# A change to a kernel

A Trainium2 kernel in raw Bass. Each change is traced through the code before it is run; then its result is given, and at the end why.

## The inputs

From the reference program:

~~~python
kernel_name = 'mk_gnn_resnorm_d1_gnn_r8_14d9f1'
_drawn_inputs = setup_inputs
def setup_inputs(seed: int=0):
    np.random.seed(seed)
    _w = jnp.asarray
    def _rec_inputs():
        import jax
        import jax.numpy as jnp
        _gk = jax.random.key(seed)
        x = -0.0006008 + 1.001 * jax.random.normal(jax.random.fold_in(_gk, 1), (6250, 256), jnp.float32)
        src = jax.random.randint(jax.random.fold_in(_gk, 2), (100000,), 0, 6250, jnp.int32)
        dst = jax.random.randint(jax.random.fold_in(_gk, 3), (100000,), 0, 6250, jnp.int32)
        _o = jnp.argsort(dst, stable=True)
        src = src[_o]
        dst = dst[_o]
        return (x, src, dst)
    x, src, dst = _rec_inputs()
    def _L0_gnn_setup():
        import jax, jax.numpy as jnp
        import numpy as np
        N_NODES = 1250
        N_EDGES = 40000
        D = 256
        key = jax.random.key(seed)
        k1, k2, k3, k4, k5 = jax.random.split(key, 5)
        x = jax.random.normal(k1, (N_NODES, D), dtype=jnp.float32)
        src = jax.random.randint(k2, (N_EDGES,), 0, N_NODES, dtype=jnp.int32)
        dst = jax.random.randint(k3, (N_EDGES,), 0, N_NODES, dtype=jnp.int32)
        s = 1.0 / np.sqrt(D)
        theta_w = jax.random.uniform(k4, (D, D), jnp.float32, -s, s)
        theta_b = jnp.zeros((D,), jnp.float32)
        phi_w = jax.random.uniform(k5, (D, D), jnp.float32, -s, s)
        phi_b = jnp.zeros((D,), jnp.float32)
        return {'x': x, 'src': src, 'dst': dst, 'theta_w': theta_w, 'theta_b': theta_b, 'phi_w': phi_w, 'phi_b': phi_b}
    _L0_gnn_all = _L0_gnn_setup()
    _L0_gnn_in = {k: v for k, v in _L0_gnn_all.items() if k in ('theta_w', 'theta_b', 'phi_w', 'phi_b')}
    del _L0_gnn_all
    return {'x': x, 'src': src, 'dst': dst, 'L0_gnn_theta_w': _L0_gnn_in['theta_w'], 'L0_gnn_theta_b': _L0_gnn_in['theta_b'], 'L0_gnn_phi_w': _L0_gnn_in['phi_w'], 'L0_gnn_phi_b': _L0_gnn_in['phi_b']}
def setup_inputs(seed=0):
    import zlib
    import numpy as np
    out = dict(_drawn_inputs(seed))
    spreads = {'L0_gnn_theta_b': (0.0, 0.1), 'L0_gnn_phi_b': (0.0, 0.1)}
    factors = {}
    for name, (base, spread) in spreads.items():
        noise = np.random.default_rng([zlib.crc32(name.encode()), seed]).standard_normal(out[name].shape)
        drawn = base * np.exp(spread * noise) if base else spread * noise
        out[name] = jnp.asarray(drawn.astype(out[name].dtype))
    for name, factor in factors.items():
        out[name] = (out[name] * factor).astype(out[name].dtype)
    return out
~~~

## The kernel

This version passes the check below. Parts that the changes do not touch are left out, as marked.

~~~python
from contextlib import ExitStack
import concourse.bass as bass
from concourse import mybir
P = 128
ALU = mybir.AluOpType
ACT = mybir.ActivationFunctionType
F32 = mybir.dt.float32
BF16 = mybir.dt.bfloat16
I32 = mybir.dt.int32
I16 = mybir.dt.int16
AX_X = mybir.AxisListType.X
FLT_MAX = 3.4028234663852886e38
EPS = 1e-5
CHUNK = 7
PARTS = (4, 3)
GROUP = 3
HELD = 6
EARLY = 51
EARLY_GROUPS = [8 + 2 * e for e in range(EARLY)]
SPLITS = 3
AT_ONCE = 4
HOT = 6
PRODUCT_SPANS = ((27, 61, 6), (61, 95, 6), (95, 123, 6), (123, 151, 6), (151, 179, 6), (179, 205, 6), (205, 231, 5))
def build(nc, x, xt, src_first, src, src_t, dst, theta_t, phi_t, theta_b, phi_b, out):
    N, D = x.shape
    NT = (N + P - 1) // P
    KC = D // P
    STEPS = src.shape[1]
    CHUNKS = NT // CHUNK
    SLOTS = HELD * GROUP
    HALF = 2 * D
    EMPTY = P * STEPS
    FAR = 1 << 20
    LAST_ROWS = N - (NT - 1) * P
    assert NT % CHUNK == 0 and CHUNKS % 2 == 1 and D % P == 0 and sum(PARTS) == CHUNK
    assert HALF < STEPS <= 2 * HALF and NT * P <= 1 << 13 and 2 * CHUNK <= SLOTS
    START = list(range(0, STEPS, GROUP))
    STOP = [min(k + GROUP, STEPS) for k in START]
    NG = len(START)
    EARLY_OF = {START[g]: e for e, g in enumerate(EARLY_GROUPS)}
    TURN_ROW_AT = {2 * e: e for e in range(EARLY)}
    TURNED_ROW_AT = {2 * e + 1: e for e in range(EARLY)}
    CONVERTED_AT = {2 * e + 3: e for e in range(EARLY)}
    PAIRS = (NT + 1) // 2
    PRODUCTS = len(PRODUCT_SPANS)
    HOT_AT = {g: [] for g in range(NG)}
    PRODUCT_OF = {}
    BATCH_GROUPS = []
    for b, (begin, stop, apart) in enumerate(PRODUCT_SPANS):
        for t in range(NT):
            HOT_AT[begin + 4 + t * (stop - begin - 4) // NT].append((b, t))
        first = stop + 6 if stop % 2 else stop + 7
        BATCH_GROUPS.append([first + apart * j for j in range(AT_ONCE)])
        for j, g in enumerate(BATCH_GROUPS[b]):
            assert START[g] not in EARLY_OF and g < NG and (b + 1 == PRODUCTS or g < PRODUCT_SPANS[b + 1][1] + 2)
            PRODUCT_OF[START[g]] = (b, j)
    SPLIT_BY = PAIRS + 2
    EVACUATE_AT = {stop: b for b, (_, stop, _) in enumerate(PRODUCT_SPANS)}
    TURN_AT = {stop + 1: b for b, (_, stop, _) in enumerate(PRODUCT_SPANS)}
    FAR_AT = {stop + 2: b for b, (_, stop, _) in enumerate(PRODUCT_SPANS)}
    SOURCES_AT = {begin - 6: b for b, (begin, _, _) in enumerate(PRODUCT_SPANS)}
    SHORT_AT = {begin: b for b, (begin, _, _) in enumerate(PRODUCT_SPANS)}
    assert SPLIT_BY <= PRODUCT_SPANS[0][0]
    MARK_AT = {4 + 4 * t: t for t in range(NT)}
    SIGN_AT = {6 + 4 * t: t for t in range(NT)}
    EDGES_AT, ENDS_AT = 4 + 4 * NT, 8 + 4 * NT
    A_FROM = PRODUCT_SPANS[-1][1] + 3
    A_AT = {A_FROM + i: [t for t in (2 * i, 2 * i + 1) if t < NT] for i in range((NT + 1) // 2)}
    X_TILES = 4
    X_AT = {112 + 8 * i: i for i in range((NT - 1) // X_TILES)}
    EMPTIED = EARLY_GROUPS[-1] + 1
    LATE = NG - 8
    KEPT = START[LATE]
    LATE_STEPS = STEPS - KEPT
    assert ENDS_AT < LATE
    assert (NT - 1) % X_TILES == 0 and EMPTIED < min(X_AT) and max(X_AT) < NG
    assert ENDS_AT < NG and max(A_AT) < NG and max(CONVERTED_AT) < LATE and max(SIGN_AT) < EDGES_AT
    GATHERED = [k for k in range(STEPS) if k not in EARLY_OF and k not in PRODUCT_OF]
    PLACE = {k: i % SLOTS for i, k in enumerate(GATHERED)}
    LANDED = 8
# ... lines 81 to 84 left out
    TAIL = [(NT - 1, 1, SLOTS - 2)]
    TAIL += [(4 * i, 4, 4 * (i % 4)) for i in range((NT - 1) // 4 - 1)]
    TAIL += [(NT - 5, 2, 12), (NT - 3, 1, 14), (NT - 2, 1, 15)]
    LAST_USER = []
    for j, (_, n, slot) in enumerate(TAIL):
        LAST_USER.append(max((i for i in range(j) if TAIL[i][2] < slot + n and slot < TAIL[i][2] + TAIL[i][1]),
                             default=None))
    NORMALISED = [sum(n for _, n, _ in TAIL[:j + 1]) for j in range(len(TAIL))]
    ON_ACT = {j: slot + n - 1 for j, (_, n, slot) in enumerate(TAIL) if n == 4}
    BY_ACT = [sum(i <= j for i in ON_ACT) for j in range(len(TAIL))]
    with ExitStack() as ctx:
        def sb(name, shape, dt=F32):
            return ctx.enter_context(nc.sbuf_tensor(name, shape, dt))
        def ps(name, shape):
            return ctx.enter_context(nc.psum_tensor(name, shape, F32))
        def sem(name):
            return ctx.enter_context(nc.semaphore(name))
        b_table = nc.dram_tensor("b_table", (NT * P, D), F32).ap()
        runmax = nc.dram_tensor("runmax", (P * STEPS + 1, D), F32).ap()
        kept_by_p = runmax[0:P * KEPT].rearrange("(p k) d -> p k d", p=P)
        late_by_p = runmax[P * KEPT:P * STEPS].rearrange("(p k) d -> p k d", p=P)
        shared = sb("shared", [P, NT * D * SPLITS // 2])
        xt_sb = shared[:, 0:2 * CHUNK * D].rearrange("p (j k n) -> p j k n", k=KC, n=P)
        split = shared[:].bitcast(BF16).rearrange("p (s t d) -> p s t d", s=SPLITS, d=D)
        a_sb = shared[:, 0:NT * D].rearrange("p (t d) -> p t d", d=D)
        xt_late = shared[:, NT * D:(NT + 2 * CHUNK) * D].rearrange("p (j k n) -> p j k n", k=KC, n=P)
        assert (NT + 2 * CHUNK) * D <= NT * D * SPLITS // 2
        work = sb("work", [P, 4 * D + max(4 * D, HOT * AT_ONCE * P // 2)])
        b_pair = work[:, 0:4 * D].rearrange("p (i j d) -> p i j d", i=2, d=D)
        rest = work[:, 4 * D:8 * D].rearrange("p (i j d) -> p i j d", i=2, d=D)
        turned = work[:, 0:KC * AT_ONCE * P].rearrange("p (k e) -> p k e", k=KC)
        hot = work[:, 4 * D:4 * D + HOT * AT_ONCE * P // 2].bitcast(BF16).rearrange("p (i e) -> p i e", i=HOT)
        assert KC * AT_ONCE * P <= 4 * D
        far = sb("far", [P, AT_ONCE, D])
        sources = sb("sources", [P, AT_ONCE, P], I32)
        short_sources = sb("short_sources", [P, 2, AT_ONCE * P], I16)
        theta_sb = sb("theta_sb", [P, KC, D])
        diff_sb = sb("diff_sb", [P, KC, D])
        bias = sb("bias", [P, D])
        bias2 = sb("bias2", [P, D])
        early = sb("early", [P, max(EARLY, NT), D])
        x_sb = early[:, 0:NT, :]
        rows = sb("rows", [P, SLOTS, D])
# ... lines 128 to 139 left out
        node = sb("node", [P, NT])
# ... lines 141 to 154 left out
        part = sb("part", [P, 1])
        ident = sb("ident", [P, P])
# ... lines 157 to 173 left out
        hist_flat = hist[:].rearrange("p u d -> p (u d)")
        dwin = hist_flat[:, 0:STEPS + 2].bitcast(I32)
        flag = hist_flat[:, 1000:1000 + STEPS]
        pos = hist_flat[:, 2000:2000 + STEPS]
        pos_i = hist_flat[:, 3000:3000 + STEPS].bitcast(I32)
        assert STEPS + 2 <= 1000 and (SLOTS - 1) * D >= 3000 + STEPS
        acc = ps("acc", [P, 4, D])
        ps_t = ps("ps_t", [P, 2, D])
        ps_b = ps("ps_b", [P, 2, D])
        ps_a = [ps("ps_a0", [P, 2, D]), ps("ps_a1", [P, 2, D])]
# ... lines 184 to 187 left out
        b_psum = [acc[:, 0, :], acc[:, 2, :], ps_t[:, 0, :], ps_b[:, 0, :], ps_a[0][:, 0, :], ps_a[1][:, 0, :],
# ... lines 189 to 198 left out
        s_bmm = sem("b_tile_in_psum")
        s_bev = sem("b_tile_evacuated")
        s_bout = [sem(f"b_chunk_written{h}") for h in range(2)]
        s_prep = sem("prep_steps")
        s_const = sem("constants_ready")
# ... lines 204 to 210 left out
        s_cbe = sem("converted_rows_copied")
# ... lines 212 to 220 left out
        s_pair = [sem(f"table_pair_loaded{i}") for i in range(2)]
        s_split1 = sem("first_parts_made")
        s_rest = sem("rests_made")
        s_split2 = sem("second_parts_made")
        s_split3 = sem("third_parts_made")
        s_sources = sem("sources_loaded")
        s_short = sem("sources_shortened")
        s_hot = sem("one_hots_made")
        s_hotused = sem("one_hots_used")
        s_prodev = sem("products_evacuated")
        s_turned = sem("products_turned")
        s_far = sem("turned_products_evacuated")
# ... lines 233 to 237 left out
        s_aev = sem("a_tile_evacuated")
# ... lines 239 to 262 left out
        def _(sp):
            by_chunk = xt.rearrange("(c j) p k n -> c p j (k n)", j=CHUNK)
            xt_flat = xt_sb.rearrange("p j k n -> p j (k n)")
            late_flat = xt_late.rearrange("p j k n -> p j (k n)")
            table = b_table.rearrange("(c j p) d -> c p j d", j=CHUNK, p=P)
            def load(c, part):
                h = c % 2
                at = slice(PARTS[0] * part, PARTS[0] + PARTS[1] * part)
                sp.dma_start(xt_flat[:, h * CHUNK + at.start:h * CHUNK + at.stop],
                             by_chunk[c][:, at]).then_inc(s_xt[h][part], 16)
            sp.dma_start(idx_first[:], src_first).then_inc(s_first, 16)
            sp.dma_start(theta_sb[:], theta_t.rearrange("(c p) d -> p c d", p=P)).then_inc(s_w, 16)
            sp.dma_start(diff_sb[:], phi_t.rearrange("(c p) d -> p c d", p=P)).then_inc(s_w, 16)
            for c in range(2):
                for part in range(2):
                    load(c, part)
            for c in range(CHUNKS):
# ... lines 280 to 285 left out
                sp.wait_ge(s_bev, (c + 1) * CHUNK)
                sp.dma_start(table[c], rows[:, h * CHUNK:(h + 1) * CHUNK, :]).then_inc(s_bout[h], 16)
            sp.wait_ge(s_none, 1)
            sp.dma_start(runmax[EMPTY:EMPTY + 1, :], none[0:1, :]).then_inc(s_noneout, 16)
            by_load = x[0:(NT - 1) * P].rearrange("(c t p) d -> c p t d", p=P, t=X_TILES)
            def load_tile(t):
                if t >= 2 * CHUNK:
                    sp.wait_ge(s_amm, t - 2 * CHUNK + 1)
                sp.dma_start(late_flat[:, t % (2 * CHUNK)],
                             xt[t].rearrange("p k n -> p (k n)")).then_inc(s_at[t % (2 * CHUNK)], 16)
            pairs = b_table.rearrange("(t p) d -> p t d", p=P)
            by_step = src_t.rearrange("(a k) e -> a k e", a=1)
            def load_pair(i):
                if i >= 2:
                    sp.wait_ge(s_rest, i - 1)
                n = min(2, NT - 2 * i)
                sp.dma_start(b_pair[:, i % 2, 0:n], pairs[:, 2 * i:2 * i + n]).then_inc(s_pair[i % 2], 16)
            sp.wait_ge(s_bout[0], 16 * (CHUNKS + 1) // 2)
            sp.wait_ge(s_bout[1], 16 * (CHUNKS // 2))
            for i in range(2):
                load_pair(i)
            for g in range(NG):
                if 1 <= g < PAIRS - 1:
                    load_pair(g + 1)
                if g in SOURCES_AT:
                    b = SOURCES_AT[g]
                    if b:
                        sp.wait_ge(s_short, b)
                    k0, apart = START[BATCH_GROUPS[b][0]], START[BATCH_GROUPS[b][1]] - START[BATCH_GROUPS[b][0]]
                    sp.dma_start(sources[:], by_step[:, k0:k0 + (AT_ONCE - 1) * apart + 1:apart, :].broadcast_to(
                        [P, AT_ONCE, P])).then_inc(s_sources, 16)
# ... lines 317 to 347 left out
        def _(pool):
            nc.gpsimd.iota(cols_i[:], pattern=[[1, P]], base=0, channel_multiplier=0).then_inc(s_iota, 1)
            nc.gpsimd.iota(part_i[:], pattern=[[1, 1]], base=0, channel_multiplier=1).then_inc(s_iota, 1)
            nc.gpsimd.iota(pos_i, pattern=[[1, STEPS]], base=0, channel_multiplier=0).then_inc(s_iota, 1)
            pool.wait_ge(s_first, 16)
            for e in range(EARLY):
                pool.indirect_dma_start(
                    out=early[:, e, :], out_offset=None, in_=x,
                    in_offset=bass.IndirectOffsetOnAxis(ap=idx_first[:, e:e + 1], axis=0)
                ).then_inc(s_xrows, 16)
            pool.wait_ge(s_idx, 16)
            pool.wait_ge(s_bout[0], 16 * (CHUNKS + 1) // 2)
            pool.wait_ge(s_bout[1], 16 * (CHUNKS // 2))
            for g in range(NG):
                these = [k for k in range(START[g], STOP[g]) if k in PLACE]
                last = GATHERED.index(these[-1])
                if last >= SLOTS:
                    pool.wait_ge(s_fold, GATHERED[last - SLOTS] + 1)
                for k in these:
                    pool.indirect_dma_start(
                        out=rows[:, PLACE[k], :], out_offset=None, in_=b_table,
                        in_offset=bass.IndirectOffsetOnAxis(ap=idx[:, k:k + 1], axis=0)
                    ).then_inc(s_got[g % LANDED] if k < STEPS - 1 else s_got_end, 16)
            for i in range(HELD):
                pool.wait_ge(s_hout[i], 16 * len(range(i, LATE, HELD)))
            pool.indirect_dma_start(
                out=fix[:], out_offset=None, in_=runmax[0:P * KEPT],
                in_offset=bass.IndirectOffsetOnAxis(ap=fix_row[:], axis=0),
                bounds_check=P * KEPT - 1, oob_is_err=False).then_inc(s_fixin, 16)
            pool.wait_ge(s_ends, 1)
            pool.wait_ge(s_noneout, 16)
            for i in range(HELD):
                pool.wait_ge(s_hout[i], 16 * len(range(i, NG, HELD)))
            pool.wait_ge(s_fixed, 1)
            pool.indirect_dma_start(
                out=runmax, out_offset=bass.IndirectOffsetOnAxis(ap=fix_row[:], axis=0), in_=late_max[:],
                in_offset=None, bounds_check=P * STEPS - 1, oob_is_err=False).then_inc(s_fixout, 16)
            pool.wait_ge(s_fixout, 16)
            for j, (t, n, slot) in enumerate(TAIL):
                if LAST_USER[j] is not None:
                    pool.wait_ge(s_taken, LAST_USER[j] + 1)
                for i in range(n):
                    pool.indirect_dma_start(
                        out=rows[:, slot + i, :], out_offset=None, in_=runmax,
                        in_offset=bass.IndirectOffsetOnAxis(ap=end_row[:, t + i:t + i + 1], axis=0)
                    ).then_inc(s_max[j], 16)
        @block.scalar
        def _(act):
# ... lines 396 to 399 left out
            for t in range(NT):
                c, j = divmod(t, CHUNK)
                if j == 0 and c >= 2:
                    act.wait_ge(s_bout[c % 2], 16 * (c // 2))
                act.wait_ge(s_bmm, t + 1)
                nc.scalar.copy(rows[:, c % 2 * CHUNK + j, :], b_psum[j]).then_inc(s_bev, 1)
            act.wait_ge(s_const, 1)
            act.wait_ge(s_xrows, 16 * EARLY)
            for g in range(NG):
                if 2 <= g < PAIRS + 2:
                    i = g - 2
                    n = min(2, NT - 2 * i)
                    act.wait_ge(s_rest, i + 1)
                    nc.scalar.copy(split[:, 1, 2 * i:2 * i + n, :], rest[:, i % 2, 0:n]).then_inc(s_split2, 1)
                if g < PAIRS:
                    n = min(2, NT - 2 * g)
                    act.wait_ge(s_pair[g % 2], 16 * (g // 2 + 1))
                    nc.scalar.copy(split[:, 0, 2 * g:2 * g + n, :], b_pair[:, g % 2, 0:n]).then_inc(s_split1, 1)
# ... lines 418 to 437 left out
                if g in SHORT_AT:
                    b = SHORT_AT[g]
                    act.wait_ge(s_sources, 16 * (b + 1))
                    if b >= 2:
                        act.wait_ge(s_hot, NT * (b - 1))
                    nc.scalar.copy(short_sources[:, b % 2, :],
                                   sources[:].rearrange("p k e -> p (k e)")).then_inc(s_short, 1)
                if g in EVACUATE_AT:
                    b = EVACUATE_AT[g]
                    act.wait_ge(s_hotused, NT * (b + 1))
                    if b:
                        act.wait_ge(s_turned, b)
                    for k in range(KC):
                        nc.scalar.copy(turned[:, k, :],
                                       ps_a[k][:].rearrange("p j d -> p (j d)")).then_inc(s_prodev, 1)
                if g in FAR_AT:
                    b = FAR_AT[g]
                    act.wait_ge(s_turned, b + 1)
                    if b:
                        act.wait_ge(s_fold, START[BATCH_GROUPS[b - 1][-1]] + 1)
                    for k in range(2):
                        nc.scalar.copy(far[:, 2 * k:2 * k + 2, :], ps_a[k][:]).then_inc(s_far, 1)
            for i in range(HELD):
                act.wait_ge(s_hout[i], 16 * len(range(i, NG, HELD)))
            def normalise(j):
                _, n, slot = TAIL[j]
                act.wait_ge(s_scale, j + 1)
                for i in range(slot, slot + n):
                    nc.scalar.activation(hist[:, i, :], hist[:, i, :], ACT.Identity, scale=rstd[:, i:i + 1],
                                         bias=shift[:, i:i + 1]).then_inc(s_norm, 1)
# ... lines 468 to 488 left out
        def _(pe):
# ... lines 490 to 505 left out
            pe.wait_ge(s_xrows, 16 * EARLY)
            for g in range(NG):
                if g in TURN_ROW_AT:
# ... lines 509 to 511 left out
                    for k in range(KC):
# ... lines 513 to 533 left out
                for b, t in HOT_AT[g]:
                    i = b * NT + t
                    if i == 0:
                        pe.wait_ge(s_split1, PAIRS)
                        pe.wait_ge(s_split2, PAIRS)
                        pe.wait_ge(s_split3, PAIRS)
                    if t == 0 and b:
                        pe.wait_ge(s_far, 2 * b)
                    pe.wait_ge(s_hot, i + 1)
                    for k in range(KC):
                        for part in range(SPLITS):
                            mm = pe.matmul(ps_a[k][:].rearrange("p j d -> p (j d)"),
                                           split[:, part, t, k * P:(k + 1) * P], hot[:, i % HOT, :],
                                           start=(t == 0 and part == 0), stop=(t == NT - 1 and part == SPLITS - 1))
                    mm.then_inc(s_hotused, 1)
                if g in TURN_AT:
                    b = TURN_AT[g]
                    pe.wait_ge(s_prodev, KC * (b + 1))
                    for j in range(AT_ONCE):
                        for k in range(KC):
                            mm = pe.transpose(ps_a[j // 2][:, j % 2, k * P:(k + 1) * P],
                                              turned[:, k, j * P:(j + 1) * P], ident[:])
# ... lines 556 to 582 left out
        def _(dve):
            prep = [0]
            def then(ins):
                prep[0] += 1
                ins.then_inc(s_prep, 1)
                dve.wait_ge(s_prep, prep[0])
# ... lines 589 to 647 left out
            dve.wait_ge(s_const, 1)
# ... lines 649 to 652 left out
            def row_at(k):
                if k in PRODUCT_OF:
                    return far[:, PRODUCT_OF[k][1], :]
                return rows[:, PLACE[k], :] if k in PLACE else early[:, EARLY_OF[k], :]
            former = none[:]
            for g in range(NG):
# ... lines 659 to 686 left out
                if 2 <= g < PAIRS + 2:
                    i = g - 2
                    n = min(2, NT - 2 * i)
                    dve.wait_ge(s_split2, i + 1)
                    nc.vector.tensor_tensor(split[:, 2, 2 * i:2 * i + n, :], rest[:, i % 2, 0:n],
                                            split[:, 1, 2 * i:2 * i + n, :], ALU.subtract).then_inc(s_split3, 1)
                if 1 <= g < PAIRS + 1:
                    i = g - 1
                    n = min(2, NT - 2 * i)
                    dve.wait_ge(s_split1, i + 1)
                    if i >= 2:
                        dve.wait_ge(s_split3, i - 1)
                    nc.vector.tensor_tensor(rest[:, i % 2, 0:n], b_pair[:, i % 2, 0:n],
                                            split[:, 0, 2 * i:2 * i + n, :], ALU.subtract).then_inc(s_rest, 1)
                for b, t in HOT_AT[g]:
                    i = b * NT + t
                    dve.wait_ge(s_short, b + 1)
                    if i >= HOT:
                        dve.wait_ge(s_hotused, i - HOT + 1)
                    elif i == 0:
                        dve.wait_ge(s_split3, PAIRS)
                    nc.vector.tensor_scalar(hot[:, i % HOT, :], short_sources[:, b % 2, :], node[:, t:t + 1], None,
                                            ALU.is_equal).then_inc(s_hot, 1)
# ... lines 710 to 741 left out
                for t in A_AT.get(g, []):
                    dve.wait_ge(s_amm, t + 1)
                    nc.vector.tensor_tensor(a_sb[:, t, :], ps_a[t % 2][:, 0, :], bias[:], ALU.add).then_inc(s_aev, 1)
# ... lines 745 to 759 left out
            def step(ins):
                done[0] += 1
                ins.then_inc(s_o, 1)
                return done[0]
            def deviations(j):
                _, n, slot = TAIL[j]
                dve.wait_ge(s_sd, j + 1)
                return step(nc.vector.reciprocal(rstd[:, slot:slot + n], sd[:, slot:slot + n]))
            def scales(j, inverted):
                _, n, slot = TAIL[j]
                these = slice(slot, slot + n)
                dve.wait_ge(s_o, inverted)
                if j in ON_ACT:
                    dve.wait_ge(s_mean, BY_ACT[j])
                nc.vector.scalar_tensor_tensor(shift[:, these], meanvar[:, these, 0], -1.0, rstd[:, these],
                                               ALU.mult, ALU.mult).then_inc(s_scale, 1)
# ... lines 776 to 807 left out
_INS = ["x", "xt", "src_first", "src", "src_t", "dst", "theta_t", "phi_t", "theta_b", "phi_b"]
def kernel(x, src, dst, L0_gnn_theta_w, L0_gnn_theta_b, L0_gnn_phi_w, L0_gnn_phi_b):
# ... lines 810 to 814 left out
    tiles = (n + P - 1) // P
# ... lines 816 to 835 left out
    for name in _INS:
        a = np.ascontiguousarray(arrays[name])
        ins[f"in_{name}"] = a
        args.append(nc.dram_tensor(f"in_{name}", a.shape, mybir.dt.from_np(a.dtype), kind="ExternalInput").ap())
    out = nc.dram_tensor("out", (n, d), F32, kind="ExternalOutput").ap()
# ... lines 841 to 844 left out
~~~

## The check

Each version is built for the chip and then run in the instruction-level simulator with its race detector on. The run must end, and the outputs must be finite and agree with the reference within bounds. A version can fail by a data race, a semaphore race, a deadlock, NaN or inf, wrong values, a read of memory that it has not written, or a refusal by the build. The simulator fills memory that was never written with NaN and refuses most reads of bytes that still belong to an earlier tile.

## Change 1, to the kernel above

~~~diff
--- before.py
+++ after.py
@@ -16,11 +16,15 @@
 GROUP = 3
 HELD = 6
 EARLY = 51
-EARLY_GROUPS = [8 + 2 * e for e in range(EARLY)]
+EARLY_GROUPS = [8 + 4 * e for e in range(EARLY)]
 SPLITS = 3
 AT_ONCE = 4
 HOT = 6
-PRODUCT_SPANS = ((27, 61, 6), (61, 95, 6), (95, 123, 6), (123, 151, 6), (151, 179, 6), (179, 205, 6), (205, 231, 5))
+PRODUCTS = 9
+HEAD = 10
+PACE = ((208, 1.84), (400, 2.3))
+APART = 4
+A_ROUND = 2
 def build(nc, x, xt, src_first, src, src_t, dst, theta_t, phi_t, theta_b, phi_b, out):
     N, D = x.shape
     NT = (N + P - 1) // P
@@ -38,42 +42,50 @@
     STOP = [min(k + GROUP, STEPS) for k in START]
     NG = len(START)
     EARLY_OF = {START[g]: e for e, g in enumerate(EARLY_GROUPS)}
-    TURN_ROW_AT = {2 * e: e for e in range(EARLY)}
-    TURNED_ROW_AT = {2 * e + 1: e for e in range(EARLY)}
-    CONVERTED_AT = {2 * e + 3: e for e in range(EARLY)}
-    PAIRS = (NT + 1) // 2
-    PRODUCTS = len(PRODUCT_SPANS)
+    TURN_ROW_AT = {4 * e + 1: e for e in range(EARLY)}
+    TURNED_ROW_AT = {4 * e + 2: e for e in range(EARLY)}
+    CONVERTED_AT = {4 * e + 4: e for e in range(EARLY)}
+    UNITS = 2 * CHUNKS
     HOT_AT = {g: [] for g in range(NG)}
+    HOT_GROUP = [0] * HEAD
+    made = 0.0
+    for g in range(NG):
+        made += next(pace for stop, pace in PACE if g < stop)
+        while HEAD + made >= len(HOT_GROUP) + 1 and len(HOT_GROUP) < PRODUCTS * NT:
+            HOT_AT[g].append(divmod(len(HOT_GROUP), NT))
+            HOT_GROUP.append(g)
+    FIRST_HOT = [HOT_GROUP[b * NT] for b in range(PRODUCTS)]
+    LAST_HOT = [HOT_GROUP[b * NT + NT - 1] for b in range(PRODUCTS)]
     PRODUCT_OF = {}
     BATCH_GROUPS = []
-    for b, (begin, stop, apart) in enumerate(PRODUCT_SPANS):
-        for t in range(NT):
-            HOT_AT[begin + 4 + t * (stop - begin - 4) // NT].append((b, t))
-        first = stop + 6 if stop % 2 else stop + 7
-        BATCH_GROUPS.append([first + apart * j for j in range(AT_ONCE)])
+    for b in range(PRODUCTS):
+        first = LAST_HOT[b] + 6 + LAST_HOT[b] % 2 + 1
+        first -= 1 - first % 2
+        BATCH_GROUPS.append([first + APART * j if b + 1 < PRODUCTS else first + 2 * j for j in range(AT_ONCE)])
         for j, g in enumerate(BATCH_GROUPS[b]):
-            assert START[g] not in EARLY_OF and g < NG and (b + 1 == PRODUCTS or g < PRODUCT_SPANS[b + 1][1] + 2)
+            assert START[g] not in EARLY_OF and g < NG - 8
             PRODUCT_OF[START[g]] = (b, j)
-    SPLIT_BY = PAIRS + 2
-    EVACUATE_AT = {stop: b for b, (_, stop, _) in enumerate(PRODUCT_SPANS)}
-    TURN_AT = {stop + 1: b for b, (_, stop, _) in enumerate(PRODUCT_SPANS)}
-    FAR_AT = {stop + 2: b for b, (_, stop, _) in enumerate(PRODUCT_SPANS)}
-    SOURCES_AT = {begin - 6: b for b, (begin, _, _) in enumerate(PRODUCT_SPANS)}
-    SHORT_AT = {begin: b for b, (begin, _, _) in enumerate(PRODUCT_SPANS)}
-    assert SPLIT_BY <= PRODUCT_SPANS[0][0]
+        assert b == 0 or LAST_HOT[b] + 2 > BATCH_GROUPS[b - 1][-1]
+    assert len(HOT_GROUP) == PRODUCTS * NT
+    EVACUATE_AT = {g: b for b, g in enumerate(LAST_HOT)}
+    TURN_AT = {g + 1 + 2 * half: (b, half) for b, g in enumerate(LAST_HOT) for half in range(2)}
+    FAR_AT = {g + 2 + 2 * half: (b, half) for b, g in enumerate(LAST_HOT) for half in range(2)}
+    SOURCES_AT = {FIRST_HOT[b] - 8: b for b in range(1, PRODUCTS)}
+    SHORT_AT = {FIRST_HOT[b] - 3: b for b in range(1, PRODUCTS)}
+    assert min(SOURCES_AT) >= 0
     MARK_AT = {4 + 4 * t: t for t in range(NT)}
     SIGN_AT = {6 + 4 * t: t for t in range(NT)}
     EDGES_AT, ENDS_AT = 4 + 4 * NT, 8 + 4 * NT
-    A_FROM = PRODUCT_SPANS[-1][1] + 3
-    A_AT = {A_FROM + i: [t for t in (2 * i, 2 * i + 1) if t < NT] for i in range((NT + 1) // 2)}
+    A_FROM = LAST_HOT[-1] + 5
+    A_AT = {A_FROM + i: list(range(A_ROUND * i, min(A_ROUND * (i + 1), NT))) for i in range(-(-NT // A_ROUND))}
     X_TILES = 4
-    X_AT = {112 + 8 * i: i for i in range((NT - 1) // X_TILES)}
+    X_AT = {EARLY_GROUPS[X_TILES * (i + 1) - 1] + 2: i for i in range((NT - 1) // X_TILES)}
     EMPTIED = EARLY_GROUPS[-1] + 1
     LATE = NG - 8
     KEPT = START[LATE]
     LATE_STEPS = STEPS - KEPT
     assert ENDS_AT < LATE
-    assert (NT - 1) % X_TILES == 0 and EMPTIED < min(X_AT) and max(X_AT) < NG
+    assert (NT - 1) % X_TILES == 0 and EMPTIED < NG and max(X_AT) < NG
     assert ENDS_AT < NG and max(A_AT) < NG and max(CONVERTED_AT) < LATE and max(SIGN_AT) < EDGES_AT
     GATHERED = [k for k in range(STEPS) if k not in EARLY_OF and k not in PRODUCT_OF]
     PLACE = {k: i % SLOTS for i, k in enumerate(GATHERED)}
@@ -92,6 +104,12 @@
     NORMALISED = [sum(n for _, n, _ in TAIL[:j + 1]) for j in range(len(TAIL))]
     ON_ACT = {j: slot + n - 1 for j, (_, n, slot) in enumerate(TAIL) if n == 4}
     BY_ACT = [sum(i <= j for i in ON_ACT) for j in range(len(TAIL))]
+    def unit(u):
+        c, part = divmod(u, 2)
+        at = range(PARTS[0] * part, PARTS[0] + PARTS[1] * part)
+        return slice(c * CHUNK + at.start, c * CHUNK + at.stop), slice(c % 2 * CHUNK + at.start, c % 2 * CHUNK + at.stop)
+    def banks(b):
+        return -b % 3, (1 - b) % 3
     with ExitStack() as ctx:
         def sb(name, shape, dt=F32):
             return ctx.enter_context(nc.sbuf_tensor(name, shape, dt))
@@ -104,20 +122,19 @@
         kept_by_p = runmax[0:P * KEPT].rearrange("(p k) d -> p k d", p=P)
         late_by_p = runmax[P * KEPT:P * STEPS].rearrange("(p k) d -> p k d", p=P)
         shared = sb("shared", [P, NT * D * SPLITS // 2])
-        xt_sb = shared[:, 0:2 * CHUNK * D].rearrange("p (j k n) -> p j k n", k=KC, n=P)
         split = shared[:].bitcast(BF16).rearrange("p (s t d) -> p s t d", s=SPLITS, d=D)
         a_sb = shared[:, 0:NT * D].rearrange("p (t d) -> p t d", d=D)
         xt_late = shared[:, NT * D:(NT + 2 * CHUNK) * D].rearrange("p (j k n) -> p j k n", k=KC, n=P)
         assert (NT + 2 * CHUNK) * D <= NT * D * SPLITS // 2
         work = sb("work", [P, 4 * D + max(4 * D, HOT * AT_ONCE * P // 2)])
-        b_pair = work[:, 0:4 * D].rearrange("p (i j d) -> p i j d", i=2, d=D)
-        rest = work[:, 4 * D:8 * D].rearrange("p (i j d) -> p i j d", i=2, d=D)
+        rest = work[:, 0:2 * PARTS[0] * D].rearrange("p (i j d) -> p i j d", i=2, d=D)
         turned = work[:, 0:KC * AT_ONCE * P].rearrange("p (k e) -> p k e", k=KC)
         hot = work[:, 4 * D:4 * D + HOT * AT_ONCE * P // 2].bitcast(BF16).rearrange("p (i e) -> p i e", i=HOT)
         assert KC * AT_ONCE * P <= 4 * D
-        far = sb("far", [P, AT_ONCE, D])
-        sources = sb("sources", [P, AT_ONCE, P], I32)
-        short_sources = sb("short_sources", [P, 2, AT_ONCE * P], I16)
+        batch = sb("batch", [P, AT_ONCE * (D + 2 * P)])
+        far = batch[:, 0:AT_ONCE * D].rearrange("p (k d) -> p k d", d=D)
+        sources = batch[:, AT_ONCE * D:AT_ONCE * (D + P)].bitcast(I32).rearrange("p (k e) -> p k e", e=P)
+        short_sources = batch[:, AT_ONCE * (D + P):AT_ONCE * (D + 2 * P)].bitcast(I16).rearrange("p (i e) -> p i e", i=2)
         theta_sb = sb("theta_sb", [P, KC, D])
         diff_sb = sb("diff_sb", [P, KC, D])
         bias = sb("bias", [P, D])
@@ -172,20 +189,25 @@
         shift = sb("shift", [P, SLOTS])
         squares = sb("squares", [P, SLOTS])
         hist_flat = hist[:].rearrange("p u d -> p (u d)")
-        dwin = hist_flat[:, 0:STEPS + 2].bitcast(I32)
-        flag = hist_flat[:, 1000:1000 + STEPS]
-        pos = hist_flat[:, 2000:2000 + STEPS]
-        pos_i = hist_flat[:, 3000:3000 + STEPS].bitcast(I32)
-        assert STEPS + 2 <= 1000 and (SLOTS - 1) * D >= 3000 + STEPS
+        rows_flat = rows[:].rearrange("p u d -> p (u d)")
+        early_flat = early[:].rearrange("p e d -> p (e d)")
+        xt_sb = hist_flat[:, 0:2 * CHUNK * D].rearrange("p (j k n) -> p j k n", k=KC, n=P)
+        dwin = batch[:, 0:STEPS + 2].bitcast(I32)
+        flag = batch[:, 1000:1000 + STEPS]
+        pos = rows_flat[:, 2 * CHUNK * D:2 * CHUNK * D + STEPS]
+        UNTOUCHED = EARLY - -(-STEPS // D)
+        pos_i = early_flat[:, UNTOUCHED * D:UNTOUCHED * D + STEPS].bitcast(I32)
+        assert STEPS + 2 <= 1000 and 1000 + STEPS <= AT_ONCE * (D + 2 * P)
+        assert 2 * CHUNK * D + STEPS <= SLOTS * D and UNTOUCHED * D + STEPS <= EARLY * D
         acc = ps("acc", [P, 4, D])
-        ps_t = ps("ps_t", [P, 2, D])
-        ps_b = ps("ps_b", [P, 2, D])
-        ps_a = [ps("ps_a0", [P, 2, D]), ps("ps_a1", [P, 2, D])]
+        ps_rows = ps("ps_rows", [P, 2, D])
+        ps_t, ps_b = ps_rows[:, 0:1, :], ps_rows[:, 1:2, :]
+        ps_a = [ps(f"ps_a{i}", [P, 2, D]) for i in range(3)]
         ps_d = ps("ps_d", [P, 4, D])
         dst_rows = ps_d[:].rearrange("p j d -> p (j d)")
         rows_of_nodes = dst_rows[:, 4 * D - NT:4 * D]
         assert STEPS <= 4 * D - NT
-        b_psum = [acc[:, 0, :], acc[:, 2, :], ps_t[:, 0, :], ps_b[:, 0, :], ps_a[0][:, 0, :], ps_a[1][:, 0, :],
+        b_psum = [acc[:, 0, :], acc[:, 2, :], ps_t[:, 0, :], ps_a[0][:, 0, :], ps_a[1][:, 0, :], ps_a[2][:, 0, :],
                   ps_d[:, 0, :]]
         assert len(b_psum) == CHUNK
         s_w = sem("weights_loaded")
@@ -218,7 +240,6 @@
         s_rowof = sem("rows_of_nodes_marked")
         s_dstrow = sem("dst_rows_of_nodes_in_psum")
         s_inrow = sem("edges_compared_in_row")
-        s_pair = [sem(f"table_pair_loaded{i}") for i in range(2)]
         s_split1 = sem("first_parts_made")
         s_rest = sem("rests_made")
         s_split2 = sem("second_parts_made")
@@ -262,6 +283,7 @@
         @block.sync
         def _(sp):
             by_chunk = xt.rearrange("(c j) p k n -> c p j (k n)", j=CHUNK)
+            by_step = src_t.rearrange("(a k) e -> a k e", a=1)
             xt_flat = xt_sb.rearrange("p j k n -> p j (k n)")
             late_flat = xt_late.rearrange("p j k n -> p j (k n)")
             table = b_table.rearrange("(c j p) d -> c p j d", j=CHUNK, p=P)
@@ -270,6 +292,10 @@
                 at = slice(PARTS[0] * part, PARTS[0] + PARTS[1] * part)
                 sp.dma_start(xt_flat[:, h * CHUNK + at.start:h * CHUNK + at.stop],
                              by_chunk[c][:, at]).then_inc(s_xt[h][part], 16)
+            def load_sources(b):
+                k0, apart = START[BATCH_GROUPS[b][0]], START[BATCH_GROUPS[b][1]] - START[BATCH_GROUPS[b][0]]
+                sp.dma_start(sources, by_step[:, k0:k0 + (AT_ONCE - 1) * apart + 1:apart, :].broadcast_to(
+                    [P, AT_ONCE, P])).then_inc(s_sources, 16)
             sp.dma_start(idx_first[:], src_first).then_inc(s_first, 16)
             sp.dma_start(theta_sb[:], theta_t.rearrange("(c p) d -> p c d", p=P)).then_inc(s_w, 16)
             sp.dma_start(diff_sb[:], phi_t.rearrange("(c p) d -> p c d", p=P)).then_inc(s_w, 16)
@@ -285,6 +311,9 @@
                     load(c + 2, 1)
                 sp.wait_ge(s_bev, (c + 1) * CHUNK)
                 sp.dma_start(table[c], rows[:, h * CHUNK:(h + 1) * CHUNK, :]).then_inc(s_bout[h], 16)
+                if c == 3:
+                    sp.wait_ge(s_const, 1)
+                    load_sources(0)
             sp.wait_ge(s_none, 1)
             sp.dma_start(runmax[EMPTY:EMPTY + 1, :], none[0:1, :]).then_inc(s_noneout, 16)
             by_load = x[0:(NT - 1) * P].rearrange("(c t p) d -> c p t d", p=P, t=X_TILES)
@@ -293,27 +322,10 @@
                     sp.wait_ge(s_amm, t - 2 * CHUNK + 1)
                 sp.dma_start(late_flat[:, t % (2 * CHUNK)],
                              xt[t].rearrange("p k n -> p (k n)")).then_inc(s_at[t % (2 * CHUNK)], 16)
-            pairs = b_table.rearrange("(t p) d -> p t d", p=P)
-            by_step = src_t.rearrange("(a k) e -> a k e", a=1)
-            def load_pair(i):
-                if i >= 2:
-                    sp.wait_ge(s_rest, i - 1)
-                n = min(2, NT - 2 * i)
-                sp.dma_start(b_pair[:, i % 2, 0:n], pairs[:, 2 * i:2 * i + n]).then_inc(s_pair[i % 2], 16)
-            sp.wait_ge(s_bout[0], 16 * (CHUNKS + 1) // 2)
-            sp.wait_ge(s_bout[1], 16 * (CHUNKS // 2))
-            for i in range(2):
-                load_pair(i)
             for g in range(NG):
-                if 1 <= g < PAIRS - 1:
-                    load_pair(g + 1)
                 if g in SOURCES_AT:
-                    b = SOURCES_AT[g]
-                    if b:
-                        sp.wait_ge(s_short, b)
-                    k0, apart = START[BATCH_GROUPS[b][0]], START[BATCH_GROUPS[b][1]] - START[BATCH_GROUPS[b][0]]
-                    sp.dma_start(sources[:], by_step[:, k0:k0 + (AT_ONCE - 1) * apart + 1:apart, :].broadcast_to(
-                        [P, AT_ONCE, P])).then_inc(s_sources, 16)
+                    sp.wait_ge(s_short, SOURCES_AT[g])
+                    load_sources(SOURCES_AT[g])
                 if g == A_FROM - 2:
                     sp.wait_ge(s_hotused, PRODUCTS * NT)
                     for t in range(2 * CHUNK):
@@ -351,6 +363,8 @@
             nc.gpsimd.iota(pos_i, pattern=[[1, STEPS]], base=0, channel_multiplier=0).then_inc(s_iota, 1)
             pool.wait_ge(s_first, 16)
             for e in range(EARLY):
+                if e == UNTOUCHED:
+                    pool.wait_ge(s_const, 1)
                 pool.indirect_dma_start(
                     out=early[:, e, :], out_offset=None, in_=x,
                     in_offset=bass.IndirectOffsetOnAxis(ap=idx_first[:, e:e + 1], axis=0)
@@ -358,6 +372,7 @@
             pool.wait_ge(s_idx, 16)
             pool.wait_ge(s_bout[0], 16 * (CHUNKS + 1) // 2)
             pool.wait_ge(s_bout[1], 16 * (CHUNKS // 2))
+            pool.wait_ge(s_rest, UNITS)
             for g in range(NG):
                 these = [k for k in range(START[g], STOP[g]) if k in PLACE]
                 last = GATHERED.index(these[-1])
@@ -397,24 +412,34 @@
             act.dma_start(idx[:], src).then_inc(s_idx, 16)
             act.dma_start(bias[:], theta_b.rearrange("(a d) -> a d", a=1).broadcast_to([P, D])).then_inc(s_bias, 16)
             act.dma_start(bias2[:], phi_b.rearrange("(a d) -> a d", a=1).broadcast_to([P, D])).then_inc(s_bias, 16)
-            for t in range(NT):
-                c, j = divmod(t, CHUNK)
-                if j == 0 and c >= 2:
+            def second_part(u):
+                tiles, _ = unit(u)
+                n = tiles.stop - tiles.start
+                act.wait_ge(s_rest, u + 1)
+                nc.scalar.copy(split[:, 1, tiles, :], rest[:, u % 2, 0:n, :]).then_inc(s_split2, 1)
+            for u in range(UNITS):
+                c, part = divmod(u, 2)
+                tiles, places = unit(u)
+                if c >= 2:
                     act.wait_ge(s_bout[c % 2], 16 * (c // 2))
-                act.wait_ge(s_bmm, t + 1)
-                nc.scalar.copy(rows[:, c % 2 * CHUNK + j, :], b_psum[j]).then_inc(s_bev, 1)
+                    act.wait_ge(s_rest, u - 3)
+                for t in range(tiles.start, tiles.stop):
+                    act.wait_ge(s_bmm, t + 1)
+                    nc.scalar.copy(rows[:, places.start + t - tiles.start, :], b_psum[t % CHUNK]).then_inc(s_bev, 1)
+                act.wait_ge(s_bev, tiles.stop)
+                nc.scalar.copy(split[:, 0, tiles, :], rows[:, places, :]).then_inc(s_split1, 1)
+                if u:
+                    second_part(u - 1)
+            second_part(UNITS - 1)
+            def shorten(b):
+                act.wait_ge(s_sources, 16 * (b + 1))
+                if b >= 2:
+                    act.wait_ge(s_hot, NT * (b - 1))
+                nc.scalar.copy(short_sources[:, b % 2, :], sources.rearrange("p k e -> p (k e)")).then_inc(s_short, 1)
+            shorten(0)
             act.wait_ge(s_const, 1)
             act.wait_ge(s_xrows, 16 * EARLY)
             for g in range(NG):
-                if 2 <= g < PAIRS + 2:
-                    i = g - 2
-                    n = min(2, NT - 2 * i)
-                    act.wait_ge(s_rest, i + 1)
-                    nc.scalar.copy(split[:, 1, 2 * i:2 * i + n, :], rest[:, i % 2, 0:n]).then_inc(s_split2, 1)
-                if g < PAIRS:
-                    n = min(2, NT - 2 * g)
-                    act.wait_ge(s_pair[g % 2], 16 * (g // 2 + 1))
-                    nc.scalar.copy(split[:, 0, 2 * g:2 * g + n, :], b_pair[:, g % 2, 0:n]).then_inc(s_split1, 1)
                 if g in CONVERTED_AT:
                     e = CONVERTED_AT[g]
                     act.wait_ge(s_cb, e + 1)
@@ -436,27 +461,21 @@
                     nc.scalar.activation(dst_rows[:, 0:STEPS], dst_rows[:, 0:STEPS], ACT.Sign, bias=node_up[:, t:t + 1],
                                          scale=-1.0, accum_out=in_row[:, t:t + 1]).then_inc(s_inrow, 1)
                 if g in SHORT_AT:
-                    b = SHORT_AT[g]
-                    act.wait_ge(s_sources, 16 * (b + 1))
-                    if b >= 2:
-                        act.wait_ge(s_hot, NT * (b - 1))
-                    nc.scalar.copy(short_sources[:, b % 2, :],
-                                   sources[:].rearrange("p k e -> p (k e)")).then_inc(s_short, 1)
+                    shorten(SHORT_AT[g])
                 if g in EVACUATE_AT:
                     b = EVACUATE_AT[g]
                     act.wait_ge(s_hotused, NT * (b + 1))
                     if b:
-                        act.wait_ge(s_turned, b)
+                        act.wait_ge(s_turned, 2 * b)
                     for k in range(KC):
                         nc.scalar.copy(turned[:, k, :],
-                                       ps_a[k][:].rearrange("p j d -> p (j d)")).then_inc(s_prodev, 1)
+                                       ps_a[banks(b)[k]][:].rearrange("p j d -> p (j d)")).then_inc(s_prodev, 1)
                 if g in FAR_AT:
-                    b = FAR_AT[g]
-                    act.wait_ge(s_turned, b + 1)
+                    b, half = FAR_AT[g]
+                    act.wait_ge(s_turned, 2 * b + half + 1)
                     if b:
                         act.wait_ge(s_fold, START[BATCH_GROUPS[b - 1][-1]] + 1)
-                    for k in range(2):
-                        nc.scalar.copy(far[:, 2 * k:2 * k + 2, :], ps_a[k][:]).then_inc(s_far, 1)
+                    nc.scalar.copy(far[:, 2 * half:2 * half + 2, :], ps_a[banks(b)[1]][:]).then_inc(s_far, 1)
             for i in range(HELD):
                 act.wait_ge(s_hout[i], 16 * len(range(i, NG, HELD)))
             def normalise(j):
@@ -503,12 +522,32 @@
             pe.wait_ge(s_const, 1)
             pe.matmul(ps_b[:, 0, 0:P], ones[:], diag[:], start=True, stop=True).then_inc(s_flags, 1)
             pe.wait_ge(s_const, 2)
+            def select(b, t):
+                i = b * NT + t
+                if i == 0:
+                    pe.wait_ge(s_split1, UNITS)
+                    pe.wait_ge(s_split2, UNITS)
+                    pe.wait_ge(s_split3, UNITS)
+                pe.wait_ge(s_hot, i + 1)
+                for k in range(KC):
+                    if t == 0 and k == 0 and b >= 2:
+                        pe.wait_ge(s_far, 2 * b - 2)
+                    if t == 0 and k == 1 and b:
+                        pe.wait_ge(s_prodev, KC * b - 1)
+                    for part in range(SPLITS):
+                        mm = pe.matmul(ps_a[banks(b)[k]][:].rearrange("p j d -> p (j d)"),
+                                       split[:, part, t, k * P:(k + 1) * P], hot[:, i % HOT, :],
+                                       start=(t == 0 and part == 0), stop=(t == NT - 1 and part == SPLITS - 1))
+                mm.then_inc(s_hotused, 1)
+            for t in range(HEAD):
+                select(0, t)
             pe.wait_ge(s_xrows, 16 * EARLY)
             for g in range(NG):
                 if g in TURN_ROW_AT:
                     e = TURN_ROW_AT[g]
                     if e:
                         pe.wait_ge(s_cte, e)
+                        pe.wait_ge(s_cbe, e)
                     for k in range(KC):
                         mm = pe.transpose(ps_t[:, 0, k * P:(k + 1) * P], early[:, e, k * P:(k + 1) * P], ident[:])
                     mm.then_inc(s_ct, 1)
@@ -532,27 +571,16 @@
                     pe.matmul(rows_of_nodes[:, t:t + 1], row_of[:], p_col[:], start=True,
                               stop=True).then_inc(s_dstrow, 1)
                 for b, t in HOT_AT[g]:
-                    i = b * NT + t
-                    if i == 0:
-                        pe.wait_ge(s_split1, PAIRS)
-                        pe.wait_ge(s_split2, PAIRS)
-                        pe.wait_ge(s_split3, PAIRS)
-                    if t == 0 and b:
-                        pe.wait_ge(s_far, 2 * b)
-                    pe.wait_ge(s_hot, i + 1)
-                    for k in range(KC):
-                        for part in range(SPLITS):
-                            mm = pe.matmul(ps_a[k][:].rearrange("p j d -> p (j d)"),
-                                           split[:, part, t, k * P:(k + 1) * P], hot[:, i % HOT, :],
-                                           start=(t == 0 and part == 0), stop=(t == NT - 1 and part == SPLITS - 1))
-                    mm.then_inc(s_hotused, 1)
+                    select(b, t)
                 if g in TURN_AT:
-                    b = TURN_AT[g]
+                    b, half = TURN_AT[g]
                     pe.wait_ge(s_prodev, KC * (b + 1))
-                    for j in range(AT_ONCE):
+                    if half:
+                        pe.wait_ge(s_far, 2 * b + 1)
+                    for j in range(2):
                         for k in range(KC):
-                            mm = pe.transpose(ps_a[j // 2][:, j % 2, k * P:(k + 1) * P],
-                                              turned[:, k, j * P:(j + 1) * P], ident[:])
+                            mm = pe.transpose(ps_a[banks(b)[1]][:, j, k * P:(k + 1) * P],
+                                              turned[:, k, (2 * half + j) * P:(2 * half + j + 1) * P], ident[:])
                     mm.then_inc(s_turned, 1)
                 if g == EDGES_AT:
                     pe.wait_ge(s_edges, 1)
@@ -645,11 +673,38 @@
             then(nc.vector.tensor_scalar(diag[:], ident[:], small[:, 1:2], None, ALU.mult))
             dve.wait_ge(s_bias, 32)
             nc.vector.tensor_tensor(bias[:], bias[:], bias2[:], ALU.add).then_inc(s_const, 1)
+            def third_part(u):
+                tiles, _ = unit(u)
+                n = tiles.stop - tiles.start
+                dve.wait_ge(s_split2, u + 1)
+                nc.vector.scalar_tensor_tensor(split[:, 2, tiles, :], split[:, 1, tiles, :], -1.0, rest[:, u % 2, 0:n, :],
+                                               ALU.mult, ALU.add).then_inc(s_split3, 1)
+            for u in range(UNITS):
+                tiles, places = unit(u)
+                dve.wait_ge(s_split1, u + 1)
+                if u >= 2:
+                    dve.wait_ge(s_split3, u - 1)
+                nc.vector.scalar_tensor_tensor(rest[:, u % 2, 0:tiles.stop - tiles.start, :], split[:, 0, tiles, :], -1.0,
+                                               rows[:, places, :], ALU.mult, ALU.add).then_inc(s_rest, 1)
+                if u:
+                    third_part(u - 1)
+            third_part(UNITS - 1)
             dve.wait_ge(s_const, 1)
             dve.wait_ge(s_flags, 1)
             then(nc.vector.tensor_scalar(carry_on[:], ps_b[:, 0, 0:P], -2.0, 1.0, ALU.mult, ALU.add))
             nc.vector.tensor_scalar(carry_on[:], carry_on[:], FLT_MAX, None, ALU.mult).then_inc(s_const, 1)
             dve.wait_ge(s_none, 1)
+            def mark_sources(b, t):
+                i = b * NT + t
+                dve.wait_ge(s_short, b + 1)
+                if i >= HOT:
+                    dve.wait_ge(s_hotused, i - HOT + 1)
+                elif i == 0:
+                    dve.wait_ge(s_split3, UNITS)
+                nc.vector.tensor_scalar(hot[:, i % HOT, :], short_sources[:, b % 2, :], node[:, t:t + 1], None,
+                                        ALU.is_equal).then_inc(s_hot, 1)
+            for t in range(HEAD):
+                mark_sources(0, t)
             def row_at(k):
                 if k in PRODUCT_OF:
                     return far[:, PRODUCT_OF[k][1], :]
@@ -684,29 +739,8 @@
                             dve.wait_ge(s_late, i)
                         nc.vector.scalar_tensor_tensor(late_max[:], new, is_fix[:, i:i + 1], late_max[:], ALU.min,
                                                        ALU.max).then_inc(s_late, 1)
-                if 2 <= g < PAIRS + 2:
-                    i = g - 2
-                    n = min(2, NT - 2 * i)
-                    dve.wait_ge(s_split2, i + 1)
-                    nc.vector.tensor_tensor(split[:, 2, 2 * i:2 * i + n, :], rest[:, i % 2, 0:n],
-                                            split[:, 1, 2 * i:2 * i + n, :], ALU.subtract).then_inc(s_split3, 1)
-                if 1 <= g < PAIRS + 1:
-                    i = g - 1
-                    n = min(2, NT - 2 * i)
-                    dve.wait_ge(s_split1, i + 1)
-                    if i >= 2:
-                        dve.wait_ge(s_split3, i - 1)
-                    nc.vector.tensor_tensor(rest[:, i % 2, 0:n], b_pair[:, i % 2, 0:n],
-                                            split[:, 0, 2 * i:2 * i + n, :], ALU.subtract).then_inc(s_rest, 1)
                 for b, t in HOT_AT[g]:
-                    i = b * NT + t
-                    dve.wait_ge(s_short, b + 1)
-                    if i >= HOT:
-                        dve.wait_ge(s_hotused, i - HOT + 1)
-                    elif i == 0:
-                        dve.wait_ge(s_split3, PAIRS)
-                    nc.vector.tensor_scalar(hot[:, i % HOT, :], short_sources[:, b % 2, :], node[:, t:t + 1], None,
-                                            ALU.is_equal).then_inc(s_hot, 1)
+                    mark_sources(b, t)
                 if g in MARK_AT:
                     t = MARK_AT[g]
                     nc.vector.tensor_scalar(reached[:], cols_b[:], first_node[:, t:t + 1], None,
@@ -741,7 +775,8 @@
                     nc.vector.memset(x_sb[96:P, NT - 1, :], 0.0).then_inc(s_pad, 1)
                 for t in A_AT.get(g, []):
                     dve.wait_ge(s_amm, t + 1)
-                    nc.vector.tensor_tensor(a_sb[:, t, :], ps_a[t % 2][:, 0, :], bias[:], ALU.add).then_inc(s_aev, 1)
+                    nc.vector.scalar_tensor_tensor(a_sb[:, t, :], ps_a[t % 2][:, 0, :], 1.0, bias[:], ALU.mult,
+                                                   ALU.add).then_inc(s_aev, 1)
             dve.wait_ge(s_fold, STEPS)
             dve.wait_ge(s_late, LATE_STEPS - 1)
             nc.vector.scalar_tensor_tensor(late_max[:], former, is_fix[:, LATE_STEPS - 1:LATE_STEPS], late_max[:],
~~~

### Trace

1. Hunks in order.
 - Constants: `EARLY_GROUPS` 8+4e, 9 products, pace tables.
 - Schedule tables: TURN_ROW, HOT_AT, BATCH_GROUPS, half-batch TURN/FAR, X_AT, A_AT.
 - Helpers `unit`, `banks`.
 - SBUF aliases: `rest`, `batch` (far, sources, short_sources, dwin, flag), `xt_sb` in hist, `pos` in rows, `pos_i` in early.
 - PSUM: `ps_rows` holds ps_t and ps_b; three `ps_a`; b_psum reordered. `s_pair` dropped.
 - SP: `load_sources(0)` at c==3; pair loads removed.
 - Pool: waits on s_const and s_rest.
 - ACT: unit loop, `shorten`, banked evacuation, half far.
 - PE: `select`, HEAD, s_cbe wait, half transposes.
 - DVE: split units, `mark_sources`, scalar_tensor_tensor for A.

2. Schedule numbers. 100000 edges over 128 partitions give STEPS 782, so NG=261 and LATE=253. Item i is placed at the first g with 10+1.84(g+1) >= i+1. LAST_HOT = 21, 47, 74, 101, 127, 154, 180, 207. For the last, 10+382.72+2.3·21 = 441.02 >= 441 gives g=228, so all 441 items are placed. FIRST_HOT = 0, 21, 48, 74 or 75 (138/1.84 is 75, so rounding decides), 101, 128, 154, 181, 208.

3. Do batch groups hit an early group or the assertions? An odd LAST gives LAST+8, an even one LAST+7, always odd; early groups are even. Batches: 29..41, 55..67, 81..93, 109..121, 135..147, 161..173, 187..199, 215..227, then 235, 237, 239, 241. All are below 253. `LAST_HOT[b] + 2 > BATCH_GROUPS[b - 1][-1]`: 49>41, 129>121, 156>147, 230>227. A_AT runs 233..257; CONVERTED ends at 204. The assertions hold.

4. Space. far 4 KiB, sources 2 KiB and short_sources 2 KiB become `batch` of 2048 floats, 8 KiB: no growth. `work` is 1024+1536=2560 floats and `rest` takes 2048. PSUM: acc 2, ps_rows 1, ps_a 3, ps_d 2 = 8 banks, exactly the eight available.

5. Prep aliases. In `batch`, dwin is 0..784, flag 1000..1782, sources 1024..1536, short 1536..2048. Can `load_sources(0)` overwrite flag early? SP first has `sp.wait_ge(s_const, 1)`, incremented by the bias add after the `then` waits. `shorten(0)` waits for s_sources 16, so it inherits that order. `pos` is 3584..4366 of rows, and chunk tiles stop at 3584; the gathers wait for `s_rest, UNITS`, issued by DVE after prep. `pos_i` begins at row 47; `if e == UNTOUCHED: pool.wait_ge(s_const, 1)` covers rows 47..50. `xt_sb` in hist (0..3584) is last read by PE's B matmuls; split1 implies s_bmm, and DVE folds only after all units.

6. Unit loop. Unit 0: tiles 0..3, places 0..3. Unit 1: tiles and places 4..6. Unit 4: tiles 14..17, places 0..3; it waits s_bout[0] 16 and `s_rest, u - 3` = 1, so unit 0 has been read. Unit 13: tiles 46..48, places 4..6, waiting s_bout[0] 48 and s_rest 10. Before the split copy, `act.wait_ge(s_bev, tiles.stop)` orders ACT's own write and read.
 DVE writes rest[u%2] after s_split3 u-1; the third part of u-2 waited for s_split2, so both readers are finished. Could ACT and DVE block each other? ACT emits split1(u), then waits s_rest u; DVE emits rest(u-1) from split1(u-1). DVE's third_part(u-1) needs second_part(u-1), which needs only that rest. No cycle. The arithmetic is -split0+rows, then -split1+rest: the right residues, with legal SBUF operands.

7. `hot` overlaps rest slot 1. At i=0 DVE waits s_split3 14, after all ACT reads. `turned` overlaps slot 0; ACT writes it after s_hotused 49, and PE had waited for split3.

8. HEAD. DVE makes hots 0..5, then waits s_hotused 1 for i=6. PE passes `s_const, 2` beforehand, because DVE reads the flags before `mark_sources`. PE needs all splits, complete by then. s_short 1 comes from ACT after its units, and its source load from SP at c==3. No cycle.

9. Product banks. banks(0)=(0,1), banks(1)=(2,0), banks(2)=(1,2), banks(3)=(0,1). Batch 1, k=0 takes bank 2, untouched since B evacuation. k=1 takes bank 0 after s_prodev 1, the first copy of batch 0. Batch 2, k=0 takes bank 1, where batch 0 transposed, after s_far 2; k=1 takes bank 2 after s_prodev 3. Batch 8 is (1,2), with s_far 14 and s_prodev 15. Each `start` clears only its own bank, so the Trainium skill's PSUM page, where first_mm clears the whole 2 KiB bank over the written quadrants, gives no interference here.

10. Halves. The first waits s_prodev 2(b+1), the second s_far 2b+1, so bank banks(b)[1] is read before reuse. Each half increments s_turned once; the next evacuation waits 2b. Can g=21 deadlock? PE issues (0,48), then blocks (1,0), k=1 on s_prodev 1; ACT at g=21 needs s_hotused 49, already incremented. At g=154 ACT also has a SIGN step first; the PE marking precedes HOT in its body. Batch 8's far copy at 230 needs the fold of group 227. All waits look back.

11. Sources: b=1 loads at g=13 after s_short 1, shortened at g=18, used at g=21. Parity reuse: shorten(2) waits s_hot 49. The slice k0:k0+37:12 gives four rows (step 6 for the last batch).

12. Shared bank ps_rows. A PE transpose to ps_t could meet a reader of ps_b, and the skill says a PE write and another engine's access on one bank and quadrant collide. `pe.wait_ge(s_cbe, e)` closes that: TURN e=1 at g=5 follows CONVERTED 0 at g=4. The carry_on read ends before s_const 2. The flags matmul now shares tile 44's bank; previously ps_b held tile 45, and the PE wait before it lies in lines 490 to 505, left out. A wait covering tile 45 (s_bev 46) covers tile 44 (s_bev 45), but that wait is not printed.

13. x loads. X_AT is 22, 38, ..., 198; load i overwrites early rows 4i..4i+3, the last folded at group 20+16i, two groups before. The SP lines around X_AT and s_pad are left out (317 to 347), so it is not visible whether the load waits for folds or whether the last tile waits for the memset near EMPTIED=209. Printed lines show neither a race nor a cycle.

14. A phase. SP waits s_hotused 441 at g=231 before xt_late overwrites split. PE starts at 233, after the far copies of g=232. DVE's scalar_tensor_tensor has one PSUM tensor input and one SBUF, computing 1.0·psum+bias: legal and equal.

15. Weighing. No fault stands in printed lines. The riskiest new access is PE's reuse of the rotating ps_a banks, closed by `pe.wait_ge(s_far, 2 * b - 2)` and `pe.wait_ge(s_prodev, KC * b - 1)`. Remaining doubt is the unseen SP code at X_AT, where a hang would be the likeliest failure. The forecast is a pass.

Verdict before the run: it passes the check (chance of passing: 77 in 100).

### Result

The version passed the check. It also gave the right result on a Trainium2 chip.

## Why change 1 passed

A near version failed with a data race:

~~~text
RaceCondition: Single-core race (core 0)
WRITE(rows) without proper synchronization with prior op READ(rows) which is DVE instruction #72, but this WRITE is only synchronized with DVE instructions through #70. The current op is SDMA packets on SWDGE queue 0 (qPoolDynamic) engines 0,1,2,3,4,5,6,7,8,9,10,11,12,13,14,15 (#51 on engine 0).
[cut]
~~~

From that version to this one:

~~~diff
--- before.py
+++ after.py
@@ -373,4 +373,5 @@
             pool.wait_ge(s_bout[0], 16 * (CHUNKS + 1) // 2)
             pool.wait_ge(s_bout[1], 16 * (CHUNKS // 2))
+            pool.wait_ge(s_rest, UNITS)
             for g in range(NG):
                 these = [k for k in range(START[g], STOP[g]) if k in PLACE]
@@ -547,4 +548,5 @@
                     if e:
                         pe.wait_ge(s_cte, e)
+                        pe.wait_ge(s_cbe, e)
                     for k in range(KC):
                         mm = pe.transpose(ps_t[:, 0, k * P:(k + 1) * P], early[:, e, k * P:(k + 1) * P], ident[:])
~~~

The new split reads the evacuated table tiles straight from `rows` on DVE: `rest` is computed from `rows[:, places, :]`. The Pool gathers then reuse `rows`. The older waits on `s_bout` only show that the tiles were evacuated and stored; they do not say that DVE has finished reading.

Without the added wait, the order reaching Pool through SP and ACT is short. The last evacuations, in unit 13, follow `second_part(11)`, which waits for `s_rest` 12. That covers units 0 to 11. Unit 12 holds places 0 to 3, and the first gather writes place 0, which DVE may still be reading.

The message names exactly this kind of pair: a SWDGE write of `rows` against DVE read #72, ordered only through #70. DVE issues rest(11), third(10), rest(12), so #70 and #72 are likely rest(11) and rest(12); the instruction numbers are not mapped to lines in print.

`pool.wait_ge(s_rest, UNITS)` requires 14 increments, so all reads end before the first gather. The rule comes from the message and the code: the next writer of a reused buffer must be synchronized with each reader's completion, for instance by a wait that covers it, directly or through another engine.

The added `s_cbe` wait guards the shared `ps_rows` bank, where the PSUM page forbids overlapping PE and reader accesses. The printed message says nothing about it; that wait removed alone is not run.

The trace in hindsight. The forecast was right. Step 12 closed the shared-bank risk with `s_cbe`. Step 5 cited `s_rest, UNITS`, but only to protect `pos`; no step set the gathers against DVE's reads of places 0 to 6, the race the near version showed. Step 15 ranked the `ps_a` rotation riskiest instead. Steps 12 and 13 said plainly that deciding lines were left out; step 14's PE start at 233 also rests on unprinted code. The pass settles, for the simulator, the doubts about the flags matmul's bank and the X_AT loads; the correct chip result adds one run's evidence.

To carry over. When a change lets another engine read a staging buffer directly, check that the next writer waits for that engine's last read, not only for the older reader's DMA, and count how far any indirect wait reaches.
